# A change to a kernel

A Trainium2 kernel in raw Bass. Each change is traced through the code before it is run; then its result is given, and at the end why.

## The inputs

From the reference program:

~~~python
kernel_name = 'mk_cond_seq_d4_seqx_r4_a5e1bf'
~~~

The reference program's inputs, by name, type and shape:

~~~text
x: float32 [8, 512, 256]
cond_256: float32 [8, 64]
L0_cond_norm_w: float32 [256, 64]
L0_cond_up_w: float32 [2048, 256]
L0_cond_down_w: float32 [256, 1024]
L1_cond_Wd: float32 [128, 256]
L1_cond_bd: float32 [128]
L1_cond_Wu: float32 [256, 128]
L1_cond_bu: float32 [256]
L1_cond_Wdd: float32 [32768, 64]
L1_cond_bdd: float32 [32768]
L1_cond_Wdu: float32 [32768, 64]
L1_cond_bdu: float32 [32768]
L2_cond_attn_gamma_w: float32 [256, 64]
L2_cond_attn_beta_w: float32 [256, 64]
L2_cond_W_q: float32 [256, 256]
L2_cond_W_k: float32 [256, 256]
L2_cond_W_v: float32 [256, 256]
L2_cond_W_o: float32 [256, 256]
L2_cond_attn_alpha_w: float32 [256, 64]
L2_cond_ffn_gamma_w: float32 [256, 64]
L2_cond_ffn_beta_w: float32 [256, 64]
L2_cond_gate_w: float32 [1024, 256]
L2_cond_hidden_w: float32 [1024, 256]
L2_cond_out_w: float32 [256, 1024]
L2_cond_out_b: float32 [256]
L2_cond_ffn_alpha_w: float32 [256, 64]
L3_cond_weight: float32 [256]
L3_cond_bias: float32 [256]
L3_cond_lin_w: float32 [256, 64]
L3_cond_lin_b: float32 [256]
~~~

## The kernel

This version passes the check below. Parts that the changes do not touch are left out, as marked.

~~~python
from contextlib import ExitStack
import concourse.bass as bass
from concourse import mybir
F32 = mybir.dt.float32
F32R = mybir.dt.float32r
BF16 = mybir.dt.bfloat16
ACT = mybir.ActivationFunctionType
ALU = mybir.AluOpType
AX = mybir.AxisListType.X
P = 128
NB, L, D = 8, 512, 256
KD = D // P
C = 64
FF = 1024
KF = FF // P
BN = 128
NH, DH = 16, 16
GH = 4
NG = NH // GH
KT = L // P
NT = NB * KT
SLOTS = 3
QROWS = SLOTS * DH
MPARTS = 2
SROWS = QROWS + MPARTS
HALF = P // 2
STORES = 2
LEAD = 7
BLK = 32
MAGIC = 12582912.0
NCHUNK = NB
CROWS = P // NCHUNK
# ... lines 33 to 45 left out
def build(nc, x, xT, condT, cond_w, vec, up_wT, down_wT, gen_w, gen_base, gen_bias,
          wqT, wkT, wvT, woT, gate_wT, hid_wT, out_wT, outT):
    ctx = ExitStack()
    with ctx:
# ... lines 50 to 68 left out
        shared = sb(ctx, "shared", [P, NB * KT * D])
# ... lines 70 to 75 left out
        qo_dram = nc.dram_tensor("q_parts", [NB, NH, QROWS, L], F32, kind="Internal").ap()
        ko_dram = nc.dram_tensor("k_parts", [NB, NH, QROWS, L], F32, kind="Internal").ap()
        gen_dram = nc.dram_tensor("generated", [2, NB, P, 256], F32, kind="Internal").ap()
        den_dram = nc.dram_tensor("denominators", [NB, NH, L], F32, kind="Internal").ap()
        rec_dram = nc.dram_tensor("reciprocals", [NB, NH, L], F32, kind="Internal").ap()
        max_dram = nc.dram_tensor("maxima", [NB, NG, MPARTS, BLK, P // BLK, BLK], F32, kind="Internal").ap()
# ... lines 82 to 85 left out
def all_stages(nc, ctx, sb, pb, sem, x, xT, condT, cond_w, vec, up_wT, down_wT,
# ... lines 87 to 89 left out
    with ctx:
# ... lines 91 to 95 left out
        ssq = sb(ctx, "ssq", [P, NT])
        rms = sb(ctx, "rms", [P, NT])
        r0 = sb(ctx, "r0", [P, NT])
# ... lines 99 to 107 left out
        mx = [sb(ctx, f"mx{i}", [P, BLK]) for i in range(2)]
        mT = sb(ctx, "mT", [P, BLK])
        dens = sb(ctx, "dens", [P, NH * L // P])
        mparts = sb(ctx, "mparts", [P, MPARTS, BLK], F32R)
# ... lines 112 to 115 left out
        def at(name, shape, dtype=F32):
            size = 2 if dtype == BF16 else 4
            for n in shape[1:]:
                size *= n
            t = nc.alloc_sbuf_tensor_at(name, shape, dtype, offset=place[0])
            place[0] += size
            assert size % 32 == 0 and place[0] <= place[1]
            return t
# ... lines 124 to 141 left out
        vtmp = at("vtmp", [P, KT, D])
# ... lines 143 to 150 left out
        tn = at("tn", [P, KD, L])
        region(0, EARLY)
        gate_lo = at("gate_lo", [P, KD, FF], F32R)
        hid_lo = at("hid_lo", [P, KD, FF], F32R)
        out_lo = at("out_lo", [P, KF, D], F32R)
        region(EARLY, LATE)
        xtok = shared[:].rearrange("p (b t d) -> p b t d", b=NB, t=KT)
        xs_hi = [at("xs_hi0", [P, KD, L], F32R)]
        xs_lo = [at("xs_lo0", [P, KD, L], F32R)]
        up_hi = at("up_hi", [P, KD, 2 * FF], F32R)
        up_lo = at("up_lo", [P, KD, 2 * FF], F32R)
        xs_f = at("xs_f", [P, KD, L])
        xs_hi.append(at("xs_hi1", [P, KD, L], F32R))
        xs_lo.append(at("xs_lo1", [P, KD, L], F32R))
        gelu = at("gelu", [P, FF])
        h = at("h", [P, FF])
        rnd = at("rnd", [P, FF])
        q = at("q", [P, FF], BF16)
        qT = at("qT", [P, KF, P], BF16)
        dq = at("dq", [P, KF, D], BF16)
        x1 = at("x1", [P, D])
# ... lines 172 to 181 stand in the diff
        region(EARLY, RINGS)
        gate_hi = at("gate_hi", [P, KD, FF], F32R)
        hid_hi = at("hid_hi", [P, KD, FF], F32R)
        ffn_hi = [at("ffn_hi0", [P, KD, L], F32R), None]
        ffn_lo = [at("ffn_lo0", [P, KD, L], F32R), None]
        out_hi0 = at("out_hi0", [P, KF // 2, D], F32R)
        out_hi1 = at("out_hi1", [P, KF // 2, D], F32R)
        out_hi = (out_hi0, out_hi1)
        region(EARLY + RINGS, GH * KT * L * 4)
        ffn_hi[1] = at("ffn_hi1", [P, KD, L], F32R)
        ffn_lo[1] = at("ffn_lo1", [P, KD, L], F32R)
        p_hi = [at(f"p_hi{i}", [P, L], F32R) for i in range(4)]
        p_lo = [at(f"p_lo{i}", [P, L], F32R) for i in range(4)]
        sum_hi = at("sum_hi", [P, L], F32R)
        sum_lo = at("sum_lo", [P, L], F32R)
        silu = [shared[:, n * L:(n + 1) * L] for n in range(2)]
        p_f = shared[:, 2 * L:3 * L]
        xsum = shared[:, 3 * L:4 * L]
        rstd = shared[:, 4 * L:5 * L]
        d = shared[:, 5 * L:7 * L].rearrange("p (k t) -> p k t", k=KD)
        fsq = shared[:, 7 * L:9 * L].rearrange("p (k t) -> p k t", k=KD)
        region(EARLY + RINGS + GH * KT * L * 4, EARLY + LATE - (EARLY + RINGS + GH * KT * L * 4))
        vaug = at("vaug", [P, KT, NH, DH + 1])
# ... lines 205 to 213 left out
        mx_ps = pb(ctx, "mx_ps", [P, 2, L])
# ... lines 215 to 217 left out
        fgate_ps = [mx_ps[:, n] for n in range(2)]
        wide_ps = [mx_ps, st_ps[0]]
        fhid_ps = [st_ps[n][:, 0] for n in range(2)]
        fout_ps = [st_ps[n][:, 1] for n in range(2)]
        A = {n: sem(ctx, "a_" + n) for n in (
            "up0_loaded up1_loaded up2_loaded up3_loaded down_loaded norm_loaded small_loaded cond_zeroed cond_loaded xT0_loaded xT1_loaded x0_loaded xT_loaded x_loaded "
            "chunk0_loaded chunk1_loaded base_loaded consts up_hi up_lo down_abs wsum wq_chain down_q "
            "cond_ps cv cvx c3 sq_chain ssq r0sq r0 xs_f xs_hi xs gate_done gelu val_done h qchain q "
            "qT_ps qT down x1 x1T_ps x1T gen_zeroed gen_ps gen gen0_stored gen1_stored gen_loaded gend basev").split()}
        S = {n: sem(ctx, "b_" + n) for n in (
            "wv av_zeroed minus vaug_ones raw_hi raw_lo setup "
            "x1_hi x1_lo g_hi g_lo l1d_ps dn_f dn_hi dn_lo l1u_ps x2 sqa addA suma_ps lna rn "
            "t h h_hi h_lo qk_ps qk_hi qk_lo qk0_out qk1_out v_ps vtmp vaug "
            "mx_zeroed mx_ready mx_free mT m_hi m_lo max_out "
            "st_ready exp av_step oaug oden0_out oden1_out opk0_in opk1_in dens_in lnd rcp rec_out den_in on on_hi on_lo op_ps x3 "
            "sqf addF sumf_ps lnf rf").split()}
        ring = [sem(ctx, f"b_ring{g}_loaded") for g in range(NG)]
        mrow = [sem(ctx, f"b_mrow{g}_loaded") for g in range(NG)]
# ... lines 236 to 246 left out
        def opening(step):
            order = [(j, i) for j in (-1, 0) for i in range(NH)]
            taken = [0]
            def upto(j, i):
                while taken[0] < len(order) and order[taken[0]] <= (j, i):
                    step(*flags(order[taken[0]][0]), order[taken[0]][1])
                    taken[0] += 1
            return upto
        def behind(j):
            return 2 if isinstance(j, int) and j == NB else 0
        def iterations(eng):
            for j in (1, 2):
                yield flags(j)
            with eng.Fori(3, NB - 1) as j:
                yield (j, True, True, True, True)
            for j in (NB - 1, NB):
                yield flags(j)
        def wait(eng, name, count):
            if not (isinstance(count, int) and count <= 0):
                eng.wait_ge(S[name], count)
        def wait_apart(eng, name, count, held):
            if isinstance(count, int):
                return wait(eng, name, count)
            value = eng.to_reg(count)
            eng.wait_ge(*held)
            eng.wait_ge(S[name], value)
        def one(ap, i):
            return ap[:, bass.ds(i, 1)]
        def x_of(b, k):
            return one(xres, b)[:, :, k].rearrange("p a t -> p (a t)")
        def x_all(b):
# ... lines 278 to 291 stand in the diff
            wait(eng, "den_in", 32 * (f + 1))
            for par in range(2):
                eng.wait_ge(S[f"opk{par}_in"], 128 * (f + 1))
            engine.tensor_tensor(opk[:], opk[:], hf[:], ALU.mult).then_inc(S["on"], 1)
        def low_heads(engine, eng, f):
            wait(eng, "on_hi", f + 1)
            engine.tensor_tensor(m_lo[:], opk[:], m_hi[:].bitcast(F32), ALU.subtract).then_inc(S["on_lo"], 1)
        ALL_SCORES = KT * NH * NB
        ALL_STEPS = 4 * NG * NB
        def batches(eng):
            yield 0, 0, True, False
            yield 1, 1, True, True
            with eng.Fori(1, NB // 2 - 1) as pair:
                for par in range(2):
                    yield 2 * pair + par, par, True, True
            yield NB - 2, 0, True, True
            yield NB - 1, 1, True, True
        stat = (av_ps, misc)
        halves = [(hh, slice(hh * L // 2, (hh + 1) * L // 2)) for hh in range(2)]
        def both(ap):
            return ap.unsqueeze(1).broadcast_to([P, KD, ap.shape[1]])
# ... lines 313 to 316 left out
        def piece(n, half):
            raw = raw_w[n][:].rearrange("p (k n) -> p k n", k=KF if n == 2 else KD)
            if n == 2:
                rows = slice(half * KF // 2, (half + 1) * KF // 2)
                return raw[:, rows], out_hi[half][:], out_lo[:, rows]
            c = slice(half * FF // 2, (half + 1) * FF // 2)
# ... lines 323 to 326 left out
        def _(sp):
# ... lines 328 to 345 left out
            for cc in range(2, NCHUNK):
                sp.wait_ge(A["gen_ps"], ROUNDS * (cc - 1))
                sp.dma_start(chunk[cc % 2][:], gen_w[cc]).then_inc(A[f"chunk{cc % 2}_loaded"], 16)
                if cc == 4:
                    sp.wait_ge(A["x1"], 2 * KT)
# ... lines 351 to 353 left out
            for half in range(2):
                sp.dma_start(gen[:, :, half * 256:(half + 1) * 256],
                             gen_dram[half].rearrange("b p n -> p b n")).then_inc(A["gen_loaded"], 16)
            def load_ring(b, g):
                if isinstance(b, int) and b == 0:
                    sp.wait_ge(A["val_done"], NT if g else NT - KT)
                else:
                    wait_apart(sp, "st_ready", 2 * (NH * (b - 1) + GH * (g + 1)), (S["raw_lo"], 3))
                sp.wait_ge(S[f"qk{g * 2 // NG}_out"], 16 * 2 * STORES * (b + 1))
                for dram, dst in ((qo_dram, qring), (ko_dram, kring)):
                    heads = dram[bass.ds(b, 1), g * GH:(g + 1) * GH, :, :].rearrange(
                        "a (c s) r q -> s (a r) c q", s=2)
                    for s in range(2):
                        sp.dma_start(dst[g][s * HALF:s * HALF + QROWS].bitcast(F32), heads[s]).then_inc(ring[g], 16)
            def store_max(b, g):
                wait(sp, "m_lo", NG * b + g + 1)
                for part in range(MPARTS):
                    sp.dma_start(max_dram[bass.ds(b, 1), g, part].rearrange("a r n q -> (a n) r q"),
                                 mparts[:, part].bitcast(F32)).then_inc(S["max_out"], 16)
            def load_max(b, g):
                wait(sp, "max_out", 16 * MPARTS * (NG * b + g + 1))
                rows = max_dram[bass.ds(b, 1), g].rearrange("a m (s r) n q -> (a m) s (r n q)", r=GH // 2 * KT)
                for s in range(2):
                    row = s * HALF + QROWS
                    sp.dma_start(qring[g][row:row + MPARTS].rearrange("m c q -> m (c q)").bitcast(F32), rows[:, s]) \
# ... lines 379 to 388 left out
            def store_heads(b, g):
                wait(sp, "oaug", NG * b + g + 1)
# ... lines 391 to 396 left out
                    sp.dma_start(opk[(h % 8) * DH:(h % 8 + 1) * DH, h // 8, :], oaug[g % 2][32 * a:32 * a + DH, :]) \
                        .then_inc(S[f"opk{g % 2}_in"], 16)
            def spread_sums(f, p):
                if p is not None:
                    wait_apart(sp, "v_ps", 2 * (p + 1), (S["raw_lo"], 3))
                    sp.wait_ge(S["raw_lo"], 3)
                wait_apart(sp, "rec_out", 16 * (f + 1), (S["raw_lo"], 3))
                sp.wait_ge(S["raw_lo"], 3)
                for k in range(KD):
                    src = rec_dram[bass.ds(f, 1), 8 * k:8 * k + 8, :].rearrange("a h q -> (a h) q")
                    sp.dma_start(hf[:, k], src.unsqueeze(1).broadcast_to([8, DH, L])).then_inc(S["den_in"], 16)
            def compact(dram, f):
                return dram[bass.ds(f, 1)].rearrange("a h (r c) -> (a h r) c", c=NH * L // P)
            def gather_sums(f):
                for half in range(2):
                    wait_apart(sp, f"oden{half}_out", 16 * NG // 2 * (f + 1), (S["raw_lo"], 3))
                    sp.wait_ge(S["raw_lo"], 3)
                sp.dma_start(dens[:], compact(den_dram, f)).then_inc(S["dens_in"], 16)
            def store_reciprocals(f):
                wait_apart(sp, "rcp", f + 1, (S["raw_lo"], 3))
                sp.dma_start(compact(rec_dram, f), dens[:]).then_inc(S["rec_out"], 16)
            def key_units():
                sp.wait_ge(S["minus"], 1)
# ... lines 420 to 428 stand in the diff
                    load_ring(b, 3)
                if i == 0 and has_f:
                    store_heads(f, 2)
                if i in (1, 5, 9) and has_b:
                    store_max(b, (i + 3) // 4)
                if i in (2, 6, 10) and has_b:
                    load_max(b, (i + 2) // 4)
                opens = isinstance(j, int) and j == 0
                if i == 5 and opens:
                    load_ring(p, 0)
                if 2 <= i < 6 and has_p:
                    store_parts(p, i - 2)
                if i == 3 and has_f:
                    store_heads(f, 3)
                if i == 4 and has_f:
                    gather_sums(f)
                if i == 6 and has_f:
                    store_reciprocals(f)
                if i == 7 and has_p and not opens:
                    load_ring(p, 0)
                if i == 7 and has_f:
# ... lines 450 to 473 left out
            opening(step)(0, NH - 1)
            for turn in iterations(sp):
                for i in range(NH):
# ... lines 477 to 479 left out
            for i in range(NH):
# ... lines 481 to 492 left out
        def _(pool):
# ... lines 494 to 504 left out
            nc.gpsimd.memset(dens[:], -1.0).then_inc(S["minus"], 1)
            for m in mx:
# ... lines 507 to 509 left out
            def split_max(G, b, g):
                wait_apart(pool, "max_out", 16 * MPARTS * G, (S["mx_zeroed"], 2))
                wait_apart(pool, "mT", G + 1, (S["mx_zeroed"], 2))
                nc.gpsimd.tensor_copy(mparts[:, 0], mT[:]).then_inc(S["m_hi"], 1)
                wait_apart(pool, "m_hi", G + 1, (S["mx_zeroed"], 2))
                sub(mparts[:, 1], mT[:], mparts[:, 0].bitcast(F32)).then_inc(S["m_lo"], 1)
            def step(j, has_a, has_p, has_b, has_f, i):
                a, p, b, f = j + 1, j, j - 1, j - 2
                if i == 0 and has_p:
                    for k in range(KD):
                        wait(pool, "h_hi", KD * p + k + 1)
                        sub(m_lo[:, k], hf[:, k], m_hi[:, k].bitcast(F32)).then_inc(S["h_lo"], 1)
                if isinstance(j, int) and j == 1 and i == 0:
                    pool.wait_ge(S["vaug_ones"], 1)
                if i < KT and has_b:
                    wait(pool, "vtmp", 2 * b + i // 2 + 1)
                    wait_apart(pool, "av_step", 4 * (NG * b - 1) + i + 1, (S["mx_zeroed"], 2))
                    nc.gpsimd.tensor_copy(vaug[:, i, :, 0:DH], vtmp[:, i].rearrange("p (h d) -> p h d", d=DH)) \
                        .then_inc(S["vaug"], 1)
                if i == 1 and has_a:
                    wait(pool, "g_hi", a + 1)
                    sub(g_lo[:], one(gen, a).rearrange("p a n -> p (a n)"), g_hi[:].bitcast(F32)) \
                        .then_inc(S["g_lo"], 1)
                if i == 5 and has_a:
                    wait(pool, "x1_hi", a + 1)
                    sub(m_lo[:], x_all(a), m_hi[:].bitcast(F32)).then_inc(S["x1_lo"], 1)
# ... lines 536 to 541 stand in the diff
                    low_heads(nc.gpsimd, pool, f)
                if i == 12 and has_a:
                    wait(pool, "sqa", a + 1)
                    nc.gpsimd.tensor_tensor(tmp[:], hf[:, 0], hf[:, 1], ALU.add).then_inc(S["addA"], 1)
                if i == 14 and has_f:
                    wait(pool, "sqf", f + 1)
                    if has_a:
                        wait(pool, "suma_ps", a + 1)
                    nc.gpsimd.tensor_tensor(tmp[:], hf[:, 0], hf[:, 1], ALU.add).then_inc(S["addF"], 1)
                for mb, g in groups_of(heads_of(j, i, has_p, has_b)):
                    split_max(NG * mb + g, mb, g)
                if i == NH - 1 and has_a:
                    wait_apart(pool, "rn", a + 1, (S["mx_zeroed"], 2))
                    if has_f:
                        wait_apart(pool, "addF", f + 1, (S["mx_zeroed"], 2))
                    for k in range(KD):
                        nc.gpsimd.tensor_tensor(hf[:, k], x_of(a, k), rn[:], ALU.mult).then_inc(S["t"], 1)
            for n, w in enumerate("qko"):
                wait(pool, "raw_hi", n + 1)
                sub(w_lo[w][:].rearrange("p k n -> p (k n)"), shared[:, n * 512:(n + 1) * 512],
                    w_hi[w][:].rearrange("p k n -> p (k n)").bitcast(F32)).then_inc(S["raw_lo"], 1)
            opening(step)(0, NH - 1)
            pool.wait_ge(A["down"], NT)
            nc.gpsimd.memset(vaug[:], 1.0).then_inc(S["vaug_ones"], 1)
            for turn in iterations(pool):
                for i in range(NH):
                    step(*turn, i)
            for i in range(NH):
                step(*ending, i)
        @block.scalar
        def _(act):
# ... lines 573 to 585 left out
            def squares(n0, n1):
                for n in range(n0, n1):
                    if n:
                        act.wait_ge(A["sq_chain"], n)
                    nc.scalar.activation(sq[:], xtok[:, n // KT, n % KT], ACT.Square,
# ... lines 591 to 605 left out
            squares(0, KT)
            roots(0, KT)
# ... lines 608 to 616 left out
            def evac_qT(n):
                act.wait_ge(A["qT_ps"], n + 1)
                if not (isinstance(n, int) and n == 0):
                    act.wait_ge(A["down"], n)
# ... lines 621 to 626 left out
            def store_round(cc, r):
# ... lines 628 to 632 left out
                for ct in range(4):
                    row = CROWS * cc + 2 * (4 * r + ct)
                    act.dma_start(gen_dram[:, :, bass.ds(row, 2), :].rearrange("h b p n -> (h b) (p n)"),
# ... lines 636 to 645 left out
            def evac_heads(b, g):
                wait(act, "av_step", 4 * (NG * b + g + 1))
# ... lines 648 to 659 left out
            def step(j, has_a, has_p, has_b, has_f, i):
# ... lines 661 to 680 left out
                if i in (6, 7) and has_p:
                    u = i - 6
                    wait(act, "v_ps", 2 * p + u + 1)
                    wait(act, "vaug", KT * p)
# ... lines 685 to 702 left out
                if has_b:
                    h = NH * b + i
                    g = i // GH
                    if i % GH == 0:
                        wait(act, "av_step", 4 * (NG * b + g - 1))
                    if isinstance(b, int) and b == 0 and i == 0:
                        wait(act, "raw_lo", 3)
                    for half in range(2):
                        wait(act, "st_ready", 2 * h + half + 1)
                        nc.scalar.activation(pbuf[g % 2][:, i % GH, 2 * half:2 * half + 2], st_ps[half][:],
# ... lines 713 to 715 left out
                if i == 5 and has_f:
                    wait_apart(act, "dens_in", 16 * (f + 1), (S["raw_hi"], 3))
                    nc.scalar.activation(dens[:], dens[:], ACT.Ln).then_inc(S["lnd"], 1)
                    wait_apart(act, "lnd", f + 1, (S["raw_hi"], 3))
                    nc.scalar.activation(dens[:], dens[:], ACT.Exp, scale=-1.0).then_inc(S["rcp"], 1)
# ... lines 721 to 744 left out
            upto = opening(step)
            for i in range(NB // 2):
                first, last = i == 0, i == NB // 2 - 1
                for c in range(2):
                    for t in range(KT):
                        n = 8 * i + 4 * c + t
                        u = 4 * c + t
                        if n in (29, 30, 31):
                            upto(0, n - 26)
                        if not first or u >= 2:
                            evac_qT(n - 2)
                        if not first or u >= 3:
                            evac_x1T(n - 3, (2 * i + (u - 3) // KT) if u >= 3 else 2 * i - 1, (t - 3) % KT)
# ... lines 758 to 761 left out
                        nc.scalar.activation(gelu[:], gate_ps[:], ACT.Gelu,
                                             scale=r0[:, bass.ds(n, 1)]).then_inc(A["gelu"], 1)
# ... lines 764 to 770 left out
                        if first and u == 2:
                            act.wait_ge(A["x_loaded"], 16 * (NB - 1))
                            squares(KT, 4 * KT)
                        if first and u == 3:
                            squares(4 * KT, NT)
                            roots(KT, NT)
# ... lines 777 to 782 left out
                        if n in ACT_PLAN:
                            upto(*ACT_PLAN[n])
            evac_qT(NT - 2)
            evac_x1T(NT - 3, NB - 1, 1)
            upto(0, 6)
            evac_qT(NT - 1)
            evac_x1T(NT - 2, NB - 1, 2)
            upto(0, 8)
            evac_x1T(NT - 1, NB - 1, 3)
            upto(0, NH - 1)
            for turn in iterations(act):
                for i in range(NH):
# ... lines 795 to 850 left out
        def _(dve):
# ... lines 852 to 876 left out
            for n in range(4):
# ... lines 878 to 882 left out
                if n == 1:
                    dve.wait_ge(A["r0sq"], 1)
                    nc.vector.reciprocal(r0[:, 0:KT], rms[:, 0:KT]).then_inc(A["r0"], 1)
            dve.wait_ge(A["down_loaded"], 16)
            nc.vector.tensor_reduce(wabs[:], down_raw, AX, ALU.add, apply_absolute_value=True) \
# ... lines 888 to 918 left out
            def residual(n, b, t):
                dve.wait_ge(A["down"], n + 1)
                if not (isinstance(n, int) and n == 0):
                    dve.wait_ge(A["x1T_ps"], n)
                nc.vector.scalar_tensor_tensor(
                    out=x1[:], in0=y_ps[:, 0:D], scalar=deq[:, t:t + 1],
                    in1=xtok[:, bass.ds(b, 1), t].rearrange("p a d -> p (a d)"),
                    op0=ALU.mult, op1=ALU.add).then_inc(A["x1"], 1)
            def generated(b):
                if b == 0:
                    dve.wait_ge(A["gen_loaded"], 32)
                nc.vector.scalar_tensor_tensor(out=gen[:, b], in0=gen[:, b], scalar=0.1, in1=base[:],
                                               op0=ALU.mult, op1=ALU.add).then_inc(A["gend"], 1)
            def turn_max(G, g):
                wait(dve, "mx_free", 16 * (G + 1))
                wait(dve, "m_lo", G)
                wait(dve, "mT", G)
                nc.vector.transpose(mT[:], mx[g % 2][:]).then_inc(S["mT"], 1)
            def step(j, has_a, has_p, has_b, has_f, i):
                a, p, b, f = j + 1, j, j - 1, j - 2
                heads = heads_of(j, i, has_p, has_b)
                maxima = [(mb, h, qt) for mb, h in heads for qt in range(KT)]
                def take_maxima(some):
# ... lines 942 to 957 stand in the diff
                    wait(dve, "qk_hi", 4 * p + m + 1)
                    nc.vector.tensor_tensor(stage[m % 2][:, 1], misc[:], stage[m % 2][:, 0].bitcast(F32),
                                            ALU.subtract).then_inc(S["qk_lo"], 1)
                if i in (10, 11) and has_a:
                    k = i - 10
                    wait(dve, "l1u_ps", KD * a + k + 1)
                    nc.vector.scalar_tensor_tensor(out=x_of(a, k), in0=misc[:],
                                                   scalar=vecs[:, V_BU, k:k + 1], in1=x_of(a, k),
                                                   op0=ALU.add, op1=ALU.add).then_inc(S["x2"], 1)
                if i - behind(j) in (12, 13) and has_f:
                    k = i - behind(j) - 12
                    wait(dve, "op_ps", KD * f + k + 1)
                    nc.vector.scalar_tensor_tensor(out=x_of(f, k), in0=misc[:],
                                                   scalar=cv[:, C_AA, k, bass.ds(f, 1)], in1=x_of(f, k),
                                                   op0=ALU.mult, op1=ALU.add).then_inc(S["x3"], 1)
# ... lines 973 to 978 stand in the diff
                first, last = i == 0, i == NB // 2 - 1
                for c in range(2):
                    for t in range(KT):
                        u = 4 * c + t
                        n = 8 * i + u
                        if not first or u >= 2:
                            m = u - 2
                            residual(n - 2, (2 * i + m // KT) if m >= 0 else 2 * i - 1, m % KT)
                        if n in DVE_PLAN:
                            upto(*DVE_PLAN[n])
                        dve.wait_ge(A["val_done"], n + 1)
                        dve.wait_ge(A["gelu"], n + 1)
                        dve.wait_ge(A["r0"], 1 if first and u < 4 else 2)
                        nc.vector.scalar_tensor_tensor(out=h[:], in0=val_ps[:], scalar=r0[:, bass.ds(n, 1)],
                                                       in1=gelu[:], op0=ALU.mult, op1=ALU.mult) \
                            .then_inc(A["h"], 1)
                        dve.wait_ge(A["h"], n + 1)
                        nc.vector.tensor_reduce(amax[:], h[:], AX, ALU.max, apply_absolute_value=True) \
                            .then_inc(A["qchain"], 1)
                        dve.wait_ge(A["qchain"], 5 * n + 1)
# ... lines 999 to 1003 left out
                        nc.vector.tensor_scalar(asc[:], arc[:], 127.0, None, ALU.mult).then_inc(A["qchain"], 1)
                        dve.wait_ge(A["qchain"], 5 * n + 4)
                        nc.vector.tensor_scalar(rnd[:], h[:], asc[:], MAGIC, ALU.mult, ALU.add) \
                            .then_inc(A["qchain"], 1)
                        dve.wait_ge(A["qchain"], 5 * n + 5)
                        if not first or u:
                            dve.wait_ge(A["qT_ps"], n)
                        nc.vector.tensor_scalar(q[:], rnd[:], MAGIC, 127.0, ALU.subtract, ALU.min) \
                            .then_inc(A["q"], 1)
                        if first and u == 0:
                            quantise_down()
                        if first and u == 2:
                            later_constants()
                        if first and u == 3:
                            dve.wait_ge(A["r0sq"], 2)
                            nc.vector.reciprocal(r0[:, KT:NT], rms[:, KT:NT]).then_inc(A["r0"], 1)
                        if t == 0 and not (last and c):
                            scaled_x(2 * i + c + 1)
                        if t == 1 and not (last and c):
                            low_x(2 * i + c + 1, 1 - c)
# ... lines 1024 to 1030 stand in the diff
            nc.vector.memset(av_ps[:], 0.0).then_inc(S["av_zeroed"], 1)
            def normalise(b, par, stage):
                if stage == 0:
                    wait(dve, "rf", b + 1)
                    for k in range(KD):
                        nc.vector.scalar_tensor_tensor(out=tn[:, k], in0=x_of(b, k),
                                                       scalar=cv[:, C_GF, k, bass.ds(b, 1)],
                                                       in1=gen[:, bass.ds(b, 1)].rearrange("p a n -> p (a n)"),
                                                       op0=ALU.mult, op1=ALU.mult).then_inc(F["t"], 1)
                if stage == 1:
                    for k in range(KD):
                        wait_ffn(dve, "t", KD * b + k + 1)
                        nc.vector.tensor_scalar(ffn_hi[par][:, k], tn[:, k], cv[:, C_BF, k, bass.ds(b, 1)], None,
                                                ALU.add).then_inc(F["h"], 1)
                if stage == 2:
                    for k in range(KD):
                        wait_ffn(dve, "h", 2 * KD * b + k + 1)
                        nc.vector.scalar_tensor_tensor(out=ffn_lo[par][:, k], in0=tn[:, k],
                                                       scalar=cv[:, C_BF, k, bass.ds(b, 1)],
                                                       in1=ffn_hi[par][:, k].bitcast(F32),
                                                       op0=ALU.add, op1=ALU.subtract).then_inc(F["h"], 1)
            def split_weights(n):
                src, hi, lo = piece(*PIECES[n])
                if n < 4:
                    wait(dve, "st_ready", 2 * (NH * (NB - 1) + GH * 2))
                else:
                    wait(dve, "st_ready", 2 * NH * NB)
# ... lines 1058 to 1061 left out
            for turn in iterations(dve):
                for i in range(NH):
                    step(*turn, i)
                    if isinstance(turn[0], int) and turn[0] == NB:
                        if 9 <= i < 13:
                            split_weights(i - 9)
                        if i == 13:
                            wait(dve, "st_ready", 2 * (NH * (NB - 1) + GH * 3))
                            wait(dve, "vaug", KT * NB)
# ... lines 1071 to 1141 left out
        def _(pe):
# ... lines 1143 to 1162 left out
            def up(ps, col, par, t, split=None):
                for half in range(2):
                    if split is not None:
                        pe.wait_ge(A["up_lo"], split + half)
                    o = col + half * 512
                    steps = [(k, a, w) for k in range(KD)
                             for a, w in hi_lo_passes((xs_hi[par], xs_lo[par]), (up_hi, up_lo))]
                    for s, (k, a, w) in enumerate(steps):
                        ins = nc.tensor.matmul(ps[:, half * 512:(half + 1) * 512],
# ... lines 1172 to 1174 left out
            def down(n):
                pe.wait_ge(A["qT"], n + 1)
                if not (isinstance(n, int) and n == 0):
                    pe.wait_ge(A["x1"], n)
                for k in range(KF):
                    ins = nc.tensor.matmul(y_ps[:, 0:D], qT[:, k], dq[:, k], start=k == 0, stop=k == KF - 1)
                ins.then_inc(A["down"], 1)
# ... lines 1182 to 1201 left out
                    pe.wait_ge(A["gen"], ROUNDS * cc + r)
                for ct in range(4):
                    ins = nc.tensor.matmul(gen_ps[32 * ct:32 * ct + 2 * NB, :],
                                           cond_diag[:].rearrange("p a b -> p (a b)"), chunk[c][:, 4 * r + ct],
                                           start=True, stop=True)
                ins.then_inc(A["gen_ps"], 1)
            free = []
            def take_misc(name_after, count_after):
                for use in free:
                    wait(pe, *use)
                free[:] = [(name_after, count_after)]
            def product(out, stat, mov, ks):
                steps = [(k, s, m) for k in ks for s, m in hi_lo_passes(stat, mov)]
                for n, (k, s, m) in enumerate(steps):
                    ins = nc.tensor.matmul(out, s(k), m(k), start=n == 0, stop=n == len(steps) - 1)
                return ins
            def cut(t, c0, n):
                return lambda k: t[:, k, c0:c0 + n]
            moving = (cut(m_hi, 0, L), cut(m_lo, 0, L))
            def mean_square(f):
# ... lines 1222 to 1233 stand in the diff
                nc.tensor.matmul(out, qring[h // GH][r:r + QROWS, h % GH // 2, qt * P:(qt + 1) * P],
                                 kring[h // GH][r:r + QROWS, h % GH // 2, :], start=True, stop=True) \
                    .then_inc(S["mx_ready"], 1)
            def step(j, has_a, has_p, has_b, has_f, i):
                a, p, b, f = j + 1, j, j - 1, j - 2
                if i == 0 and not isinstance(j, int):
                    free[:] = [("lnf", j - 2)]
                elif i == 0 and j == NB - 1:
                    free[:] = [("lnf", j - 2)]
                if isinstance(j, int) and (j, i) == (-1, 7):
                    pe.wait_ge(A["gen"], ROUNDS * NCHUNK)
# ... lines 1245 to 1255 stand in the diff
                    pe.wait_ge(A["x1"], NT)
# ... lines 1257 to 1263 stand in the diff
                has_av = (has_b and i >= GH) or (has_f and i < GH)
                def weigh_values():
                    vb, vg = (b, i // GH - 1) if i >= GH else (f, NG - 1)
                    kt = i % GH
                    G = NG * vb + vg
                    if kt == 0:
                        wait(pe, "exp", 2 * GH * (G + 1))
                        wait(pe, "oaug", G)
                    if vg == 0:
                        wait(pe, "vaug", KT * vb + kt + 1)
                    for c in range(GH):
                        ins = nc.tensor.matmul(av_ps[32 * c:32 * c + DH + 1, :], vaug[:, kt, GH * vg + c, :],
                                               pbuf[vg % 2][:, c, kt, :], start=kt == 0, stop=kt == KT - 1)
                    ins.then_inc(S["av_step"], 1)
                for half in range(2):
                    if has_b:
                        wait(pe, "exp", 2 * (NH * b + i) + half - 1)
                    for kt in (2 * half, 2 * half + 1):
                        if has_b:
                            g, r = i // GH, i % 2 * HALF
                            ins = nc.tensor.matmul(st_ps[half][:, kt % 2],
# ... lines 1285 to 1291 stand in the diff
                        weigh_values()
                if 1 <= i < 5 and has_p:
                    m = i - 1
                    take_misc("qk_lo", 4 * p + m + 1)
                    n = "qk"[m // 2]
                    o = (m % 2) * P
                    wait(pe, "h_hi", KD * (p + 1))
                    for k in range(KD):
                        for w in (w_lo[n], w_hi[n]):
                            nc.tensor.matmul(misc[:], w[:, k, o:o + P], m_hi[:, k],
                                             start=k == 0 and w is w_lo[n], stop=False)
                    wait(pe, "h_lo", KD * (p + 1))
                    for k in range(KD):
                        ins = nc.tensor.matmul(misc[:], w_hi[n][:, k, o:o + P], m_lo[:, k],
                                               start=False, stop=k == KD - 1)
                    ins.then_inc(S["qk_ps"], 1)
                if i in (5, 6) and has_p:
                    take_misc("vtmp", 2 * p + i - 5 + 1)
                    for t in range(2):
                        kt = 2 * (i - 5) + t
                        for k in range(KD):
# ... lines 1313 to 1340 left out
            upto = opening(step)
            free[:] = []
            for i in range(NB // 2):
                first = i == 0
                for c in range(2):
                    for t in range(KT):
# ... lines 1347 to 1350 left out
                        if not first or u:
                            pe.wait_ge(A["gelu"], n)
                        up(gate_ps, FF, c, t, 1 if first and not u else None).then_inc(A["gate_done"], 1)
                        if first and u == 0:
                            pe.wait_ge(A["consts"], 8)
                        if first and u == 1:
                            pe.wait_ge(A["down_q"], 1)
                        if not first or u >= 2:
                            down(n - 2)
                        if (n, "gate") in PE_PLAN:
                            upto(*PE_PLAN[n, "gate"])
                        if not first or u:
                            pe.wait_ge(A["h"], n)
                        up(val_ps, 0, c, t, 3 if first and not u else None).then_inc(A["val_done"], 1)
                        if first and u == 0:
                            setup_products()
                        if not first or u >= 1:
                            transpose_q(n - 1)
                        if not first or u >= 2:
                            transpose_x1(n - 2)
                        if round_of(n):
                            cc, r = round_of(n)
# ... lines 1373 to 1384 stand in the diff
                for i in range(NH):
                    step(*turn, i)
            def ffn_product(out, stat, mov, ks, first=True, last=True):
                steps = [(k, s, m) for k in ks for s, m in hi_lo_passes(stat, mov)]
                for n, (k, s, m) in enumerate(steps):
                    ins = nc.tensor.matmul(out, s(k), m(k), start=first and n == 0, stop=last and n == len(steps) - 1)
                return ins
            def gate(b, f, rows):
                n = KF * b + f
                if isinstance(b, int) and n == 0:
                    wait(pe, "mx_free", ALL_SCORES)
                    wait_ffn(pe, "w_lo", 4)
                if f == 0:
                    wait_ffn(pe, "h", 2 * KD * (b + 1))
                wait_ffn(pe, "silu", n - 1)
                ffn_product(fgate_ps[f % 2], (lambda k: gate_hi[:, k, f * P:(f + 1) * P],
                                              lambda k: gate_lo[:, k, f * P:(f + 1) * P]),
                            rows, range(KD)).then_inc(F["gate_done"], 1)
            rows = (lambda k: ffn_hi[0][:, k], lambda k: ffn_lo[0][:, k])
            gate(0, 0, rows)
            gate(0, 1, rows)
            for i in range(GH):
                step(*ending, i)
            wait(pe, "exp", 2 * NH * NB)
            for b, par, makes, ends in batches(pe):
                rows = (lambda k: ffn_hi[par][:, k], lambda k: ffn_lo[par][:, k])
                for f in range(KF):
# ... lines 1412 to 1437 left out
                    if f in (2, 5) and ends:
                        if isinstance(b, int) and b == 1:
                            wait(pe, "oaug", NG * NB)
# ... lines 1441 to 1458 left out
def kernel(**inputs):
# ... lines 1460 to 1472 left out
    down = a["L1_cond_Wdd"].reshape(BN, KD, P, C).transpose(3, 2, 1, 0).reshape(C, P * KD * BN)
    up = a["L1_cond_Wdu"].reshape(D, BN, C).transpose(2, 1, 0).reshape(C, BN * D)
    gen_w = np.concatenate([down, up]).reshape(P, NCHUNK, 8, L).transpose(1, 0, 2, 3)
# ... lines 1476 to 1495 left out
~~~

## The check

Each version is built for the chip and then run in the instruction-level simulator with its race detector on. The run must end, and the outputs must be finite and agree with the reference within bounds. A version can fail by a data race, a semaphore race, a deadlock, NaN or inf, wrong values, a read of memory that it has not written, or a refusal by the build. The simulator fills memory that was never written with NaN and refuses most reads of bytes that still belong to an earlier tile.

## Change 1, to the kernel above

~~~diff
--- before.py
+++ after.py
@@ -172,10 +172,10 @@
         sq = at("sq", [P, D])
         base = at("base", [P, 512])
         region(EARLY, LATE)
-        qring, kring = [], []
-        for g in range(NG):
-            qring.append(at(f"qring{g}", [P, GH // 2, L], F32R))
-            kring.append(at(f"kring{g}", [P, GH // 2, L], F32R))
+        qring = [at("qring0", [P, GH // 2, L], F32R)]
+        kunits = at("kring", [P, NG, GH // 2, L], F32R)
+        kring = [kunits[:, g] for g in range(NG)]
+        qring += [at(f"qring{g}", [P, GH // 2, L], F32R) for g in range(1, NG)]
         pbuf = [shared[:].rearrange("p (a k t) -> p a k t", a=GH, k=KT),
                 at("pbuf1", [P, GH, KT, L])[:]]
         RINGS = NG * GH * L * 4
@@ -278,14 +278,12 @@
             return one(xres, b).rearrange("p a k t -> p (a k) t")
         def heads_of(j, i, has_p, has_b):
             if isinstance(j, int) and j == 0:
-                return [(0, i + LEAD - NH)] if 0 <= i + LEAD - NH < GH else []
+                return []
             if isinstance(j, int) and j == 1 and GH + 2 * i < LEAD + i:
                 return [(0, GH + 2 * i), (0, GH + 2 * i + 1)]
             if i + LEAD < NH:
                 return [(j - 1, i + LEAD)] if has_b else []
             return [(j, i + LEAD - NH)] if has_p else []
-        def is_wide(j):
-            return isinstance(j, int) and j == 0
         def groups_of(heads):
             return [(mb, h // GH) for mb, h in heads if h % GH == GH - 1]
         def normalise_heads(engine, eng, f):
@@ -420,9 +418,7 @@
                 for s in range(2):
                     for part in range(MPARTS):
                         row = s * HALF + QROWS + part
-                        for g in range(NG):
-                            sp.dma_start(kring[g][row:row + 1].bitcast(F32), dens[0:HALF // NG, :]) \
-                                .then_inc(S["setup"], 16)
+                        sp.dma_start(kunits[row:row + 1].bitcast(F32), dens[0:HALF, :]).then_inc(S["setup"], 16)
             def step(j, has_a, has_p, has_b, has_f, i):
                 b, p, f = j - 1, j, j - 2
                 if i == 0 and has_b:
@@ -536,6 +532,8 @@
                 if i == 8 and has_a:
                     wait(pool, "dn_hi", a + 1)
                     sub(dn_lo, tmp[:], dn_hi.bitcast(F32)).then_inc(S["dn_lo"], 1)
+                if isinstance(j, int) and j == 0 and i == 9:
+                    split_max(0, 0, 0)
                 if i == 9 and has_f:
                     normalise_heads(nc.gpsimd, pool, f)
                 if i == 10 and has_f:
@@ -942,16 +940,10 @@
                     for mb, h, qt in some:
                         n = KT * (NH * mb + h) + qt
                         col = (h % 2 * (GH // 2) + h % GH // 2) * KT + qt
-                        if is_wide(j):
-                            if qt % 2:
-                                wait(dve, "mx_ready", n + 1)
-                                nc.vector.tensor_reduce(mx[0][:, col - 1:col + 1], wide_ps[n // 2 % 2][:], AX,
-                                                        ALU.max).then_inc(S["mx_free"], 2)
-                        else:
-                            wait(dve, "mx_ready", n + 1)
-                            nc.vector.tensor_reduce(mx[h // GH % 2][:, col:col + 1], mx_ps[:, qt % 2], AX,
-                                                    ALU.max).then_inc(S["mx_free"], 1)
-                early = 1 if i in (1, 2, 10) and not is_wide(j) else 2
+                        wait(dve, "mx_ready", n + 1)
+                        nc.vector.tensor_reduce(mx[h // GH % 2][:, col:col + 1], mx_ps[:, qt % 2], AX,
+                                                ALU.max).then_inc(S["mx_free"], 1)
+                early = 1 if i in (1, 2, 10) else 2
                 take_maxima(maxima[:early])
                 if 2 <= i < 6 and has_p:
                     m = i - 2
@@ -973,6 +965,12 @@
                 take_maxima(maxima[early:])
                 for mb, g in groups_of(heads):
                     turn_max(NG * mb + g, g)
+            def first_maxima(h):
+                for half in range(2):
+                    wait(dve, "mx_ready", KT * h + 2 * half + 2)
+                    col = (h % 2 * (GH // 2) + h // 2) * KT + 2 * half
+                    nc.vector.tensor_reduce(mx[0][:, col:col + 2], wide_ps[half][:], AX, ALU.max) \
+                        .then_inc(S["mx_free"], 2)
             upto = opening(step)
             dve.wait_ge(S["mx_zeroed"], 2)
             for i in range(NB // 2):
@@ -1024,7 +1022,10 @@
                         if 20 <= n < 20 + NB:
                             generated(n - 20)
             residual(NT - 2, NB - 1, 2)
-            upto(0, 9)
+            for head in range(GH):
+                first_maxima(head)
+            turn_max(0, 0)
+            upto(0, 10)
             residual(NT - 1, NB - 1, 3)
             upto(0, NH - 1)
             dve.wait_ge(A["x1T"], NT)
@@ -1222,12 +1223,12 @@
                 take_misc("lnf", f + 1)
                 wait(pe, "addF", f + 1)
                 nc.tensor.matmul(misc[:], mean_w[:], tmp[:], start=True, stop=True).then_inc(S["sumf_ps"], 1)
-            def max_scores(mb, h, qt, wide):
+            def max_scores(mb, h, qt, wide=False):
                 n = KT * (NH * mb + h) + qt
                 r = h % 2 * HALF
                 if wide:
-                    wait(pe, "mx_free", n // 2 * 2 - 2)
-                    out = wide_ps[n // 2 % 2][:, qt % 2]
+                    wait(pe, "mx_free", KT * (h - 1) + qt // 2 * 2 + 2)
+                    out = wide_ps[qt // 2][:, qt % 2]
                 else:
                     wait(pe, "mx_free", n - 1)
                     out = mx_ps[:, qt % 2]
@@ -1245,11 +1246,8 @@
                 if isinstance(j, int) and (j, i) == (0, 1):
                     wait(pe, "raw_lo", 3)
                     pe.wait_ge(S["wv"], 1)
-                if isinstance(j, int) and (j, i) == (0, NH - LEAD):
-                    pe.wait_ge(A["gelu"], NT)
-                    pe.wait_ge(A["h"], NT)
                 if isinstance(j, int) and (j, i) == (1, 0):
-                    pe.wait_ge(S["setup"], 16 * 2 * MPARTS * NG)
+                    pe.wait_ge(S["setup"], 16 * 2 * MPARTS)
                     pe.wait_ge(S["av_zeroed"], 1)
                     wait(pe, "mx_free", KT * GH)
                     pe.wait_ge(A["qT"], NT)
@@ -1257,7 +1255,7 @@
                 heads = heads_of(j, i, has_p, has_b)
                 for mb, h in heads:
                     mg = h // GH
-                    if h % GH == 0 or (isinstance(j, int) and j == 0 and i == NH - LEAD):
+                    if h % GH == 0:
                         pe.wait_ge(ring[mg], 64 * (mb + 1))
                 if has_b and i % GH == 0:
                     pe.wait_ge(mrow[i // GH], 32 * (b + 1))
@@ -1285,7 +1283,7 @@
                                                    kring[g][r:r + SROWS, i % GH // 2, kt * P:(kt + 1) * P],
                                                    qring[g][r:r + SROWS, i % GH // 2, :], start=True, stop=True)
                         for m in range(kt * len(heads), (kt + 1) * len(heads)):
-                            max_scores(*heads[m // KT], m % KT, is_wide(j))
+                            max_scores(*heads[m // KT], m % KT)
                     if has_b:
                         ins.then_inc(S["st_ready"], 1)
                     if half == 0 and has_av:
@@ -1373,12 +1371,26 @@
                             generate(cc, r, cc % 2)
                         if (n, "val") in PE_PLAN:
                             upto(*PE_PLAN[n, "val"])
+            def first_maxima(h):
+                if h == 0:
+                    pe.wait_ge(A["gelu"], NT)
+                    pe.wait_ge(ring[0], 64)
+                for qt in range(KT):
+                    if (h, qt) == (0, 2):
+                        pe.wait_ge(A["h"], NT)
+                    max_scores(0, h, qt, True)
             down(NT - 2)
-            upto(0, 6)
+            first_maxima(0)
+            upto(0, 5)
             transpose_q(NT - 1)
             transpose_x1(NT - 2)
+            first_maxima(1)
+            upto(0, 7)
+            first_maxima(2)
+            down(NT - 1)
             upto(0, 9)
-            down(NT - 1)
+            first_maxima(3)
+            upto(0, 10)
             transpose_x1(NT - 1)
             upto(0, NH - 1)
             for turn in iterations(pe):
~~~

### Trace

1. Hunks in order.
 - Hunk 1 replaces the interleaved `qring{g}`/`kring{g}` allocations by `qring0`, then one `kunits` [P, 4, 2, 512], then `qring1..3`.
 - Hunk 2 makes `heads_of` return nothing for j = 0 and drops `is_wide`.
 - Hunk 3 replaces the four unit-row DMAs per row by one into `kunits`; `setup` now ends at a smaller count.
 - Hunk 4 adds `split_max(0, 0, 0)` on GpSimd at (0, 9).
 - Hunks 5 to 7 remove the wide branch on VectorE and add `first_maxima(h)`, `turn_max(0, 0)` and `upto(0, 10)`.
 - Hunks 8 to 12 change the `mx_free` waits of wide scores, the `setup` count and the ring wait, and move the `gelu`/`h` waits.
 - The last hunk interleaves `first_maxima` with the end of the opening on TensorE.

2. Shapes of the unit rows. One row of `kunits` is 4·2·512 = 4096 elements. The source `dens[0:HALF, :]` is 64 rows of NH·L/P = 64 elements, also 4096. Four DMAs (s in 0..1, part in 0..1) give 4·16 = 64, and TensorE waits `16 * 2 * MPARTS` = 64, the full count. Rows 48, 49, 112 and 113 do not meet `load_ring`, which writes `s * HALF:s * HALF + QROWS`, that is 0..47 and 64..111. The unit rows close.

3. Byte offsets inside the ring region, from EARLY.
 - Each ring is 2·512·4 = 4096 bytes; the total is still 8·4096 = 32768 = RINGS.
 - Before: group g occupied 8192·g to 8192·(g+1), qring then kring.
 - Now: qring0 0–4096, kring0 4096–8192, kring1 8192–12288, kring2 12288–16384, kring3 16384–20480, qring1 20480–24576, qring2 24576–28672, qring3 28672–32768.

4. Does the new order collide with the opening's buffers under the same bytes? `xs_hi0` is at 0–4096, `xs_lo0` at 4096–8192, `up_hi` at 8192–24576, `up_lo` from there. `load_ring(0, 0)` may run at `val_done` 28, when only `xs_hi[1]`/`xs_lo[1]` and the up weights are still read. qring0 and kring0 lie exactly over `xs_hi0` and `xs_lo0`, so this is sound. Groups 1 to 3 wait `val_done` NT. The call site of `key_units` is in lines left out.

5. Does the new order collide with the buffers of the last stage? `region(EARLY, RINGS)` puts `gate_hi` at 0–8192 (2·1024·4), `hid_hi` at 8192–16384, `ffn_hi0` at 16384–20480, `ffn_lo0` at 20480–24576, `out_hi0` and `out_hi1` from 24576 to 32768.
 - Before, `gate_hi` covered group 0, `hid_hi` group 1, `ffn_hi0`/`ffn_lo0` group 2 and `out_hi` group 3.
 - Now `hid_hi` covers kring1 and kring2, and `ffn_hi0` covers kring3.

6. What orders the writer of `hid_hi`? In `split_weights`, n < 4 waits `wait(dve, "st_ready", 2 * (NH * (NB - 1) + GH * 2))` = 2·(112 + 8) = 240. That is the end of heads 0..7 of batch 7: groups 0 and 1 only. The calls are `if 9 <= i < 13: split_weights(i - 9)` in turn j = NB.
 - `piece` gives n == 2 for the out weights, and `out_hi` has two halves, so the four pieces with the early wait plausibly are the gate and hid halves. `PIECES` itself is not printed.
 - A hid half writes `[:, :, c]`, 2048 bytes at k = 0 and 2048 at k = 1: the first half at 8192–10240 and 12288–14336, the second at 10240–12288 and 14336–16384. The k = 1 parts are kring2.

7. Who reads kring2 then? TensorE at j = 8, i = 8..11 uses `kring[g][r:r + SROWS, i % GH // 2, kt * P:(kt + 1) * P]` with g = 2, raising `st_ready` from 240 to 248. VectorE is released at 240, before any of these. In that turn `heads_of` gives no heads (i + 7 < 16 selects batch j − 1 = 7 for i < 9, and for i ≥ 9 has_p is needed, which is false when j = NB). So from i = 9 VectorE takes no maxima that would tie it to TensorE. Its `op_ps` waits are at i = 14, 15 because of `behind(j)`. Lines 1058–1061 are left out and could hold a further wait; the printed wait names only groups 0 and 1.

8. A second instance that does not lean on `PIECES`: at i == 13 VectorE waits `2 * (NH * (NB - 1) + GH * 3)` = 248, the end of group 2, and the printed context fits `normalise(0, ...)` starting there. Stage 1 writes `ffn_hi[par]`, and `ffn_hi0` now covers kring3, which TensorE reads at i = 12..15 (`st_ready` 249..256). The call is left out, but the count 248 suited group 2's bytes, and no printed line raises it.

9. Is the overlap only apparent, through disjoint partitions? `hid_hi` spans all 128 partitions, and the reads take rows 0..49 and 64..113. Bytes do overlap. If the write lands first, the scores of heads 8..11 are also wrong, but an unordered VectorE write against a TensorE read is met first by the race detector.

10. Wide scores. At h = 0 the waits are −2 (skipped) and 0; at h = 1 they are 2 and 4. `mx_free` 2 follows the read of `wide_ps[0]`, 4 that of `wide_ps[1]`, so each bank pair is free before reuse. VectorE waits `mx_ready` KT·h + 2·half + 2, the second score of the pair. The column formula gives the old one for h < 4. `turn_max(0, 0)` waits `mx_free` 16, met by eight increments of 2. The next narrow score n = 16 waits 15.

11. Could the new interleaving deadlock? VectorE runs all four `first_maxima` before `upto(0, 10)`, while TensorE runs `upto(0, 5)`, `upto(0, 7)` and `upto(0, 9)` between them. TensorE's step (0, 5) takes `misc` after `qk_lo` 4, which VectorE issues in step (0, 5); whether `DVE_PLAN` reaches that is left out. `down(NT - 1)` needs `x1` 31, which `residual(NT - 2)` supplies beforehand, and `qT` 32 from ScalarE after `upto(0, 6)`, whose `v_ps` TensorE gives in `upto(0, 5)`. Nothing printed shows a cycle.

12. GpSimd: `split_max(0, 0, 0)` at (0, 9) waits `mT` 1, which VectorE gives from `turn_max(0, 0)` ahead of `upto(0, 10)`. The loop over `groups_of` no longer adds it for j = 0, so it happens once.

13. Weighing. The re-laid rings break the match between groups and the last stage's buffers: kring2 lies under `hid_hi`, written after 240, and kring3 under `ffn_hi0`. The conflict does not depend on timing luck for a detector, since no printed wait orders it. A deadlock in the opening is possible only through unseen plans. The forecast is a data race on the ring bytes in the last turn.

Verdict before the run: it fails with a data race (chance of passing: 7 in 100).

### Result

The version failed with a data race.

~~~text
RaceCondition: Single-core race (core 0)
WRITE(hid_hi_102) without proper synchronization with prior op READ(kring_96) which is PE instruction #3328, but this WRITE is only synchronized with PE instructions through #3327.
Prior Instruction I-9857 :  PE Matmult wait:S[b_exp]>=241 out=[dt.float32@st_ps0_42_set:[[1024, 128], [1, 512]]] in=[dt.float32r@qring2_98_set+65536:[[1024, 50], [1, 512]], dt.float32r@kring_96_set+264192:[[4096, 50], [1, 128]]] start_tensor_calc=True stop_tensor_calc=True tile_size=(64, 128) tile_position=(64, 0) 
Current Instruction I-5207 : DVE TensorCopy wait:S[c_weights1_loaded]>=16 out=[dt.float32r@hid_hi_102_set:[[2048, 128], [1024, 2], [1, 512]]] in=[dt.float32@hid_raw_73_set:[[2048, 128], [1024, 2], [1, 512]]]  update:S[c_w_hi]++1
~~~

## Trying a fix

Steps 6 and 7 found it. TensorE #3328 waits `b_exp` 241, so it is head 9; `kring_96+264192` is partition 64, element 2048: kring2. The `hid_hi_102` copy is ordered only through #3327. Step 8's `ffn_hi0` over kring3 is the same slip; group release times must match bytes.

~~~diff
--- before.py
+++ after.py
@@ -175,5 +175,5 @@
         qring = [at("qring0", [P, GH // 2, L], F32R)]
         kunits = at("kring", [P, NG, GH // 2, L], F32R)
-        kring = [kunits[:, g] for g in range(NG)]
+        kring = [kunits[:, c] for c in (0, 3, 1, 2)]
         qring += [at(f"qring{g}", [P, GH // 2, L], F32R) for g in range(1, NG)]
         pbuf = [shared[:].rearrange("p (a k t) -> p a k t", a=GH, k=KT),
@@ -182,8 +182,8 @@
         region(EARLY, RINGS)
         gate_hi = at("gate_hi", [P, KD, FF], F32R)
+        ffn_hi = [at("ffn_hi0", [P, KD, L], F32R), None]
+        out_hi0 = at("out_hi0", [P, KF // 2, D], F32R)
         hid_hi = at("hid_hi", [P, KD, FF], F32R)
-        ffn_hi = [at("ffn_hi0", [P, KD, L], F32R), None]
         ffn_lo = [at("ffn_lo0", [P, KD, L], F32R), None]
-        out_hi0 = at("out_hi0", [P, KF // 2, D], F32R)
         out_hi1 = at("out_hi1", [P, KF // 2, D], F32R)
         out_hi = (out_hi0, out_hi1)
~~~

`gate_hi` now covers group 0 and `hid_hi` kring1 and qring1, both finished at 240. `ffn_hi0` and `ffn_lo0` cover kring2 and qring2, finished at 248; the `out_hi` halves cover group 3, finished at 256. The total stays 32768 bytes, `kunits` stays one tensor, and group 0 still lies over `xs_hi0` and `xs_lo0`. The remaining risk is a later race or a wait in left-out lines, which weighs little. Chance of passing: 88 in 100.

The patched version passed the check.

The patched version passed the check and was not run on a chip. The patch cures the race by placement and adds no wait. It keeps `kunits`, its four unit-row DMAs and the `setup` count, and gives up only the numeric order of groups inside `kunits`. The race over `ffn_hi0` rests on the left-out `normalise` call and appeared in no message. Its mend passed along with the rest and was not tested alone.

## Why change 1 failed

The deciding rule is the code's own match of wait counts to bytes. A buffer written after `st_ready` 240 may lie only over groups 0 and 1, and one written after 256 may lie over any group. The interleaved rings kept that match with `hid_hi` over group 1. The Trainium skill's architecture page calls unsynchronised concurrent access to one memory a real hazard, so a chip could read weights as keys.

The trace in hindsight. Steps 6 and 7 decided it. Step 7 is false in "VectorE is released at 240, before any of these": at i = 8 the maxima of head 15 wait on scores issued through TensorE's step 8, so head 8 is ordered and heads 9..11 are exposed. Its clause "In that turn `heads_of` gives no heads" is false too: that turn gives heads 7..15 at i = 0..8, and none only from i = 9. Step 9 is false likewise in "the scores of heads 8..11 are also wrong": only those of 9..11 can be.

Step 6 inferred `PIECES`, and the message confirms a `hid_hi` half. Step 8 inferred the `normalise` call, and no run shows that second overlap. The patched version lacks it, since kring3 now lies under `out_hi0`. Step 11 left the plans open; the patched version keeps that interleaving and ends.

To carry over. When a change reorders tensors placed at fixed offsets, redraw the byte map of every later region over the same bytes, and check that each overwriting instruction is ordered, by its own wait or by an earlier one on its engine, after the last reader of the tensor now beneath it.
